# A change to a kernel

A Trainium2 kernel in Tile for eight cores. Each change is traced through the code before it is run; then its result is given, and at the end why.

## The inputs

From the reference program:

~~~python
kernel_name = 'mk_hybrid_d1_jaxref_r8_67dea5'
~~~

The reference program's inputs, by name, type and shape, before any split over the cores:

~~~text
L0_attn_a_x: bfloat16 [8, 512, 128]
L0_attn_a_Wi: bfloat16 [128, 512]
L0_attn_a_bi: bfloat16 [512]
L0_attn_a_Wx: bfloat16 [256, 384]
L0_attn_a_bx: bfloat16 [384]
L0_attn_a_Wdt: bfloat16 [64, 256]
L0_attn_a_bdt: bfloat16 [256]
L0_attn_a_A_log: bfloat16 [256, 64]
L0_attn_a_Dp: bfloat16 [256]
L0_attn_a_Wo: bfloat16 [256, 128]
L0_attn_a_bo: bfloat16 [128]
L0_attn_a_gamma: bfloat16 [128]
L0_attn_a_beta: bfloat16 [128]
L0_attn_b_Lambda_re: bfloat16 [64]
L0_attn_b_Lambda_im: bfloat16 [64]
L0_attn_b_B: bfloat16 [64, 128, 2]
L0_attn_b_C: bfloat16 [128, 64, 2]
L0_attn_b_D: bfloat16 [128]
L0_attn_b_log_step: bfloat16 [64, 1]
L0_ffn_Wg: bfloat16 [128, 8]
L0_ffn_W1: bfloat16 [8, 128, 256]
L0_ffn_W2: bfloat16 [8, 128, 256]
L0_ffn_W3: bfloat16 [8, 256, 128]
~~~

## The kernel

This version passes the check below.

~~~python
import math
import concourse.bass as bass
import concourse.tile as tile
from concourse import mybir
BF = mybir.dt.bfloat16
FP16 = mybir.dt.float16
F32 = mybir.dt.float32
I32 = mybir.dt.int32
ALU = mybir.AluOpType
ACT = mybir.ActivationFunctionType
L, D, DI, NS = 512, 128, 256, 64
NCH, CT = 4, 128
CHUNKS = ((0, 128), (128, 128), (256, 128), (384, 128))
SEG = 129
NAA = 4
UE = 16 * SEG
NE, HID = 8, 256
TWO_PI = 2.0 * math.pi
MAGIC = 12582912.0
def input_shard_spec():
    return {"L0_attn_a_x": (("core_a", "core_b", "hbm"), None, None)}
def kernel(tc, ins, outs):
    nc = tc.nc
    V, S, P, T, SY = nc.vector, nc.scalar, nc.gpsimd, nc.tensor, nc.sync
    g = {k[3:]: v for k, v in ins.items()}
    out = outs[0]
    from contextlib import ExitStack
    with ExitStack() as es, nc.allow_non_contiguous_dma(reason="small parameter loads"):
        cst = es.enter_context(tc.tile_pool(name="cst", bufs=1))
        big = es.enter_context(tc.tile_pool(name="big", bufs=2))
        dr = es.enter_context(tc.tile_pool(name="dr", bufs=1, space=bass.MemoryType.DRAM))
        psY = es.enter_context(tc.tile_pool(name="psY", bufs=2, space=bass.MemoryType.PSUM))
        psM = es.enter_context(tc.tile_pool(name="psM", bufs=6, space=bass.MemoryType.PSUM))
        def ct(shape, dt, name):
            return cst.tile(shape, dt, name=name)
        def mm_ps(shape=None, dt=F32):
            return psM.tile(shape or [128, 512], dt, name="psm")
        man = es.enter_context(tc.manual_schedule(engines={mybir.EngineType.Activation, mybir.EngineType.DVE,
                                                           mybir.EngineType.Pool, mybir.EngineType.PE, mybir.EngineType.SP}))
        x_sb = ct([128, NCH, D], BF, "x_sb")
        xr = g["attn_a_x"][0].rearrange("(c p) d -> p c d", p=128)
        wi = ct([128, 4 * 128], BF, "wi")
        wx = ct([128, 2, 384], BF, "wx")
        wdt = ct([64, DI], BF, "wdt")
        bi = ct([128, 4], BF, "bi")
        bx = ct([128, 3], BF, "bx")
        bxB = ct([64, 1], BF, "bxB")
        bdt = ct([128, 2], BF, "bdt")
        bdt2 = ct([128, 4], BF, "bdt2")
        dp = ct([128, 2], BF, "dp")
        alog = ct([128, 2, NS], BF, "alog")
        lp = ct([128, 3], BF, "lp")
        wo = ct([128, 2, D], BF, "wo")
        borow = ct([1, D], BF, "borow")
        gam = ct([128, D], BF, "gam")
        bet = ct([128, D], BF, "bet")
        dvec = ct([128, 1], BF, "dvec")
        w1 = ct([128, NE, HID], BF, "w1")
        w2 = ct([128, NE, HID], BF, "w2")
        w3 = ct([128, NE, 2, D], BF, "w3")
        wg = ct([128, NE], BF, "wg")
        bsb = ct([128, 2 * D], BF, "bsb")
        csb = ct([128, 2 * NS], BF, "csb")
        wof = ct([128, 2, D], F32, "wof")
        borf = ct([1, D], F32, "borf")
        onesf = ct([1, 128], F32, "onesf")
        def colvec(eng, t, src):
            eng.dma_start(out=t[:], in_=src[:].rearrange("(k p) -> p k", p=128))
        SY.dma_start(out=x_sb[:, 0:1, :], in_=xr[:, 0:1, :])
        S.dma_start(out=wi[:], in_=g["attn_a_Wi"][:, :])
        S.dma_start(out=wx[:], in_=g["attn_a_Wx"][:, :].rearrange("(k p) n -> p k n", p=128))
        colvec(SY, bi, g["attn_a_bi"])
        SY.dma_start(out=wdt[:], in_=g["attn_a_Wdt"][:, :])
        colvec(SY, bx, g["attn_a_bx"])
        colvec(SY, bdt, g["attn_a_bdt"])
        SY.dma_start(out=bxB[:], in_=g["attn_a_bx"][64:128].unsqueeze(1))
        for half in range(2):
            SY.dma_start(out=bdt2[64 * half:64 * half + 64, :], in_=g["attn_a_bdt"][:].rearrange("(b p) -> p b", p=64))
        SY.dma_start(out=x_sb[:, 1:4, :], in_=xr[:, 1:4, :])
        SY.dma_start(out=bet[:], in_=g["attn_a_beta"][:].unsqueeze(0).broadcast_to([128, D]))
        def tabs(name):
            S.preload_act_table_set(name)
        EXPT, SILU, SPLUS = "natural_log_exp_and_others", "silu_and_others", "softplus"
        ident = ct([128, 128], FP16, "ident")
        identf = ct([128, 128], F32, "identf")
        ones_f = ct([128, 128], BF, "ones_f")
        a_f = ct([128, 2, NS], F32, "a_f")
        DG0 = 32
        alog2 = ct([128, 4, NS], BF, "alog2")
        dgA = ct([128, 4, NS - DG0, 64], FP16, "dgA")
        dd = ct([128, 4, L], FP16, "dd")
        ident2 = ct([128, 64], FP16, "ident2")
        wdt2 = ct([64, 4, 2, 64], BF, "wdt2")
        V.memset(ones_f[:], 1.0)
        P.dma_start(out=alog[:], in_=g["attn_a_A_log"][:, :].rearrange("(h p) n -> p h n", p=128))
        P.affine_select(out=identf[:], in_=ones_f[:], pattern=[[-1, 128]], base=0, channel_multiplier=1,
                        compare_op=ALU.is_equal, fill=0.0)
        for half in range(2):
            P.dma_start(out=alog2[64 * half:64 * half + 64], in_=g["attn_a_A_log"][:, :].rearrange("(b p) n -> p b n", p=64))
        P.tensor_copy(out=ident[:], in_=identf[:])
        P.tensor_tensor(out=ident2[:], in0=ident[:, 0:64], in1=ident[:, 64:128], op=ALU.add)
        AAs = [ct([128, UE], F32, f"AA{i}") for i in range(NAA)]
        for a_ in AAs:
            P.memset(a_[:].rearrange("p (n t) -> p n t", t=SEG)[:, :, 0:1], 0.0)
        def sm(name, w=1):
            return ct([128, w], F32, "s5_" + name)
        lre, step, th, rho = sm("lre"), sm("step"), sm("th"), sm("rho")
        cs = sm("cs", 2)
        rrs = [sm("rr0"), sm("rr1")]
        xn = ct([128, NCH, D], F32, "xn")
        xb = ct([128, NCH, D], F32, "xb")
        delta = ct([128, 2, L], F32, "delta")
        u = ct([128, 2, L], F32, "u")
        g1 = ct([128, 2, L], F32, "g1")
        g2 = ct([128, 2, L], F32, "g2")
        bdram = dr.tile([NS, L], F32, name="bdram")
        outc = ct([128, NCH, D], BF, "outc")
        cy = ct([128, 2, NS], F32, "cy")
        xp = es.enter_context(tc.tile_pool(name="xp", bufs=3, reuse_waits="tile"))
        pro_es = ExitStack()
        pro = pro_es.enter_context(tc.tile_pool(name="pro", bufs=1))
        def pt(shape, dt, name):
            return pro.tile(shape, dt, name=name)
        mvs = pt([128, NCH, 2], F32, "mv")
        xnh = pt([128, L], FP16, "xnh")
        xnl = pt([128, L], FP16, "xnl")
        xs = pt([128, 2, L], F32, "xs")
        xsh = pt([128, 2, L], FP16, "xsh")
        xsl = pt([128, 2, L], FP16, "xsl")
        sres = pt([128, 2, L], F32, "sres")
        cf = pt([128, 2, L], F32, "cf")
        dB = pt([64, L], FP16, "dB")
        Bh = pt([64, CT], FP16, "Bh")
        Bl = pt([64, CT], FP16, "Bl")
        Bf = pt([64, L], F32, "Bf")
        eps = ct([128, 1], F32, "eps")
        V.memset(eps[:], 1e-5)
        def rstd(var, n):
            lv = xp.tile([128, n], F32, name=f"lv{n}")
            r = xp.tile([128, n], F32, name=f"rs{n}")
            S.activation(out=lv[:], in_=var, func=ACT.Ln, bias=eps[:])
            S.activation(out=r[:], in_=lv[:], func=ACT.Exp, scale=-0.5)
            return r
        def drain(*gs):
            for g_ in gs:
                for _ in g_:
                    pass
        def diag_build():
            a_2 = pt([128, 4, NS - DG0], F32, "a_2")
            a_hi = pt([128, 4, NS - DG0], FP16, "a_hi")
            a_s = pt([128, 4, NS - DG0], F32, "a_s")
            S.activation(out=a_2[:], in_=alog2[:, :, DG0:NS], func=ACT.Exp)
            yield
            P.tensor_scalar(out=a_2[:], in0=a_2[:], scalar1=-1.0, scalar2=-60000.0, op0=ALU.mult, op1=ALU.max)
            P.tensor_copy(out=a_hi[:], in_=a_2[:])
            P.tensor_copy(out=a_s[0:64], in_=a_hi[0:64])
            P.tensor_tensor(out=a_s[64:128], in0=a_2[64:128], in1=a_hi[64:128], op=ALU.subtract)
            yield
            W = 8
            for j in range(0, NS - DG0, W):
                for b in range(4):
                    P.tensor_tensor(out=dgA[:, b, j:j + W, :], in0=ident2[:].unsqueeze(1).broadcast_to([128, W, 64]),
                                    in1=a_s[:, b, j:j + W].unsqueeze(2).broadcast_to([128, W, 64]), op=ALU.mult)
                    if b % 2 == 1:
                        yield
        def p_inproj(blk, t0, n):
            ps = mm_ps([128, n])
            T.matmul(ps[:], wi[:, blk * 128:(blk + 1) * 128], xnh[:, t0:t0 + n], start=True, stop=False)
            T.matmul(ps[:], wi[:, blk * 128:(blk + 1) * 128], xnl[:, t0:t0 + n], start=False, stop=True)
            return ps
        def xdbl(lo, hi, t0, n):
            ps = mm_ps([128, n])
            i = 0
            for t_ in (xsh, xsl):
                for k in range(2):
                    T.matmul(ps[:hi - lo], wx[:, k, lo:hi], t_[:, k, t0:t0 + n], start=(i == 0), stop=(i == 3))
                    i += 1
            return ps
        def front(c0, n, extra_silu):
            t0, n_ = 128 * c0, 128 * n
            ts = slice(t0, t0 + n_)
            st = pt([128, n, 6], F32, f"st{c0}")
            for c in range(n):
                V.bn_stats(out=st[:, c, :], in_=x_sb[:, c0 + c, :])
            for c in range(n):
                V.bn_aggr(out=mvs[:, c0 + c, :], in_=st[:, c, :])
            if extra_silu:
                yield
            r = rstd(mvs[:, c0:c0 + n, 1], n)
            if extra_silu:
                yield
            else:
                S.activation(out=a_f[:], in_=alog[:], func=ACT.Exp)
                tabs(SILU)
            psT = mm_ps([128, n_])
            for c in range(n):
                V.tensor_scalar(out=xn[:, c0 + c, :], in0=x_sb[:, c0 + c, :], scalar1=mvs[:, c0 + c, 0:1], scalar2=r[:, c:c + 1],
                                op0=ALU.subtract, op1=ALU.mult)
                T.transpose(psT[:, c * 128:(c + 1) * 128], xn[:, c0 + c, :], identf[:])
            yield
            if extra_silu:
                S.activation(out=xnh[:, ts], in_=psT[:], func=ACT.Copy)
                yield
            else:
                V.tensor_copy(out=xnh[:, ts], in_=psT[:])
            V.tensor_tensor(out=xnl[:, ts], in0=psT[:], in1=xnh[:, ts], op=ALU.subtract)
            pss = [p_inproj(blk, t0, n_) for blk in range(2)]
            if not extra_silu:
                V.tensor_copy(out=wdt2[:], in_=wdt[:].rearrange("p (b m) -> p b m", b=4).unsqueeze(2).broadcast_to([64, 4, 2, 64]))
            yield
            if extra_silu:
                tabs(SILU)
            for blk in range(2):
                S.activation(out=xs[:, blk, ts], in_=pss[blk][:], func=ACT.Silu, bias=bi[:, blk:blk + 1])
            if extra_silu:
                for blk in range(2):
                    ps = p_inproj(2 + blk, 0, L)
                    S.activation(out=sres[:, blk, :], in_=ps[:], func=ACT.Silu, bias=bi[:, 2 + blk:3 + blk])
                for j in range(2):
                    S.activation(out=cs[:, j:j + 1], in_=rrs[j][:], func=ACT.Sin)
                tabs(EXPT)
            else:
                tabs(SPLUS)
            yield
            for blk in range(2):
                V.tensor_copy(out=xsh[:, blk, ts], in_=xs[:, blk, ts])
            for blk in range(2):
                V.tensor_tensor(out=xsl[:, blk, ts], in0=xs[:, blk, ts], in1=xsh[:, blk, ts], op=ALU.subtract)
            psd = xdbl(0, 64, t0, n_)
            psb = xdbl(64, 128, t0, n_)
            yield
            V.tensor_scalar(out=dB[:, ts], in0=psd[0:64, :], scalar1=bx[0:64, 0:1], scalar2=None, op0=ALU.add)
            S.activation(out=Bf[:, ts], in_=psb[0:64, :], func=ACT.Identity, bias=bxB[:])
            if not extra_silu:
                V.tensor_copy(out=Bh[:], in_=Bf[:, ts])
                V.tensor_tensor(out=Bl[:], in0=Bf[:, ts], in1=Bh[:], op=ALU.subtract)
            SY.dma_start(out=bdram[:, ts], in_=Bf[:, ts])
            psx = []
            for h in range(2):
                ps = mm_ps([128, n_])
                T.matmul(ps[:], wdt[:, h * 128:(h + 1) * 128], dB[:, ts], start=True, stop=True)
                psx.append(ps)
            if extra_silu:
                tabs(SPLUS)
            for h in range(2):
                S.activation(out=delta[:, h, ts], in_=psx[h][:], func=ACT.Softplus, bias=bdt[:, h:h + 1])
            for b in range(4):
                ps = mm_ps([128, n_])
                T.matmul(ps[:], wdt2[:, b].rearrange("p r m -> p (r m)"), dB[:, ts], start=True, stop=True)
                S.activation(out=dd[:, b, ts], in_=ps[:], func=ACT.Softplus, bias=bdt2[:, b:b + 1])
            tabs(EXPT)
            yield
            if extra_silu:
                yield
            for h in range(2):
                V.tensor_tensor(out=u[:, h, ts], in0=delta[:, h, ts], in1=xs[:, h, ts], op=ALU.mult)
        def late_loads():
            colvec(SY, dp, g["attn_a_Dp"])
            for half in range(2):
                ps_ = slice(64 * half, 64 * half + 64)
                SY.dma_start(out=lp[ps_, 0:1], in_=g["attn_b_Lambda_re"][:].unsqueeze(1))
                SY.dma_start(out=lp[ps_, 1:2], in_=g["attn_b_Lambda_im"][:].unsqueeze(1))
                SY.dma_start(out=lp[ps_, 2:3], in_=g["attn_b_log_step"][:, :])
            SY.dma_start(out=gam[:], in_=g["attn_a_gamma"][:].unsqueeze(0).broadcast_to([128, D]))
            SY.dma_start(out=dvec[:], in_=g["attn_b_D"][:].unsqueeze(1))
            SY.dma_start(out=borow[:], in_=g["attn_a_bo"][:].unsqueeze(0))
            SY.dma_start(out=wo[:], in_=g["attn_a_Wo"][:, :].rearrange("(k p) n -> p k n", p=128))
            for half in range(2):
                ps_ = slice(64 * half, 64 * half + 64)
                SY.dma_start(out=bsb[ps_, :], in_=g["attn_b_B"][:, :, :].rearrange("p h r -> p (h r)"))
            SY.dma_start(out=csb[:], in_=g["attn_b_C"][:, :, :].rearrange("h p r -> h (p r)"))
            SY.dma_start(out=wg[:], in_=g["ffn_Wg"][:, :])
        def w_loads():
            SY.dma_start(out=w1[:], in_=g["ffn_W1"][:, :, :].rearrange("e c h -> c e h"))
            SY.dma_start(out=w2[:], in_=g["ffn_W2"][:, :, :].rearrange("e c h -> c e h"))
            SY.dma_start(out=w3[:], in_=g["ffn_W3"][:, :, :].rearrange("e (b p) c -> p e b c", p=128))
        def angles():
            P.tensor_scalar(out=lre[:], in0=lp[:, 0:1], scalar1=-1e-4, scalar2=None, op0=ALU.min)
            S.activation(out=step[:], in_=lp[:, 2:3], func=ACT.Exp)
            yield
            S.activation(out=rho[:], in_=lre[:], func=ACT.Exp, scale=step[:])
            P.tensor_tensor(out=th[:], in0=lp[:, 1:2], in1=step[:], op=ALU.mult)
            for j, off in ((0, 0.25), (1, 0.0)):
                kk, rr = sm(f"kk{j}"), rrs[j]
                P.tensor_scalar(out=kk[:], in0=th[:], scalar1=1.0 / TWO_PI, scalar2=off, op0=ALU.mult, op1=ALU.add)
                P.tensor_scalar(out=kk[:], in0=kk[:], scalar1=MAGIC, scalar2=None, op0=ALU.add)
                P.tensor_scalar(out=kk[:], in0=kk[:], scalar1=-MAGIC, scalar2=None, op0=ALU.add)
                P.tensor_scalar(out=rr[:], in0=th[:], scalar1=off * TWO_PI, scalar2=None, op0=ALU.add)
                P.tensor_scalar(out=kk[:], in0=kk[:], scalar1=-TWO_PI, scalar2=None, op0=ALU.mult)
                P.tensor_tensor(out=rr[:], in0=rr[:], in1=kk[:], op=ALU.add)
                P.tensor_scalar(out=rr[:], in0=rr[:], scalar1=3.1415925, scalar2=-3.1415925, op0=ALU.min, op1=ALU.max)
        def late_prologue():
            for h in range(2):
                ps = xdbl(128 + 128 * h, 256 + 128 * h, 0, L)
                yield
                S.activation(out=cf[:, h, :], in_=ps[:], func=ACT.Identity, bias=bx[:, 1 + h:2 + h])
            yield
            for h in range(2):
                P.tensor_tensor(out=g1[:, h, :], in0=cf[:, h, :], in1=sres[:, h, :], op=ALU.mult)
                yield
            for h in range(2):
                V.scalar_tensor_tensor(out=g2[:, h, :], in0=xs[:, h, :], scalar=dp[:, h:h + 1], in1=sres[:, h, :],
                                       op0=ALU.mult, op1=ALU.mult)
                yield
            P.tensor_tensor(out=xb[:], in0=x_sb[:], in1=bet[:].unsqueeze(1).broadcast_to([128, NCH, D]), op=ALU.add)
            P.tensor_copy(out=wof[:], in_=wo[:])
            P.tensor_copy(out=borf[:], in_=borow[:])
            P.memset(onesf[:], 1.0)
        ubs, hhs, bosd, ypd, X = {}, {}, {}, {}, {}
        units = []
        for ci, (t0, n_) in enumerate(CHUNKS):
            nq = UE // (n_ + 1)
            for q in range(NS // nq):
                for h in range(2):
                    units.append((ci, t0, n_, nq, q * nq, h))
        NU = len(units)
        first_of = {}
        for i, x_ in enumerate(units):
            first_of.setdefault(x_[0], i)
        def v3(t, n_):
            return t[:].rearrange("p (n t) -> p n t", t=SEG)
        def bos_load(qi):
            ci, t0, n_, nq, n0, h = units[qi]
            t = big.tile([128, nq, n_], F32, name="bos")
            SY.dma_start(out=t[:], in_=bdram[n0:n0 + nq, t0:t0 + n_].unsqueeze(0).broadcast_to([128, nq, n_]))
            bosd[ci, n0] = t
        def halfrange(s):
            qi, p = s // 2, s % 2
            nq = units[qi][3]
            return qi, p, range(p * nq // 2, (p + 1) * nq // 2)
        def exps(s):
            if s >= 2 * NU:
                return
            qi, p, jr = halfrange(s)
            ci, t0, n_, nq, n0, h = units[qi]
            AA = AAs[qi % NAA]
            if n0 >= (DG0 if ci == 0 else 48):
                for j in range(jr[0], jr[-1] + 1, 4):
                    pe = mm_ps([128, 4, CT])
                    for m in range(4):
                        for s2 in range(2):
                            T.matmul(pe[64 * s2:64 * s2 + 64, m, :], dgA[:, 2 * h + s2, n0 - DG0 + j + m, :], dd[:, 2 * h + s2, t0:t0 + n_],
                                     start=True, stop=True)
                    S.activation(out=v3(AA, n_)[:, j:j + 4, 1:SEG], in_=pe[:], func=ACT.Exp)
                return
            for j in jr:
                S.activation(out=v3(AA, n_)[:, j, 1:SEG], in_=delta[:, h, t0:t0 + n_], func=ACT.Exp, scale=a_f[:, h, n0 + j:n0 + j + 1])
        bps = []
        def bcast_first():
            for j in range(4):
                ps = mm_ps([128, 4, 128])
                for m in range(4):
                    n = 4 * j + m
                    T.matmul(ps[:, m, :], ident[0:64, n:n + 1].broadcast_to([64, 128]), Bh[:], start=True, stop=False)
                    T.matmul(ps[:, m, :], ident[0:64, n:n + 1].broadcast_to([64, 128]), Bl[:], start=False, stop=True)
                bps.append(ps)
        def ubm(s):
            if s >= 2 * NU:
                return
            qi, p, jr = halfrange(s)
            ci, t0, n_, nq, n0, h = units[qi]
            if p == 0:
                ubs[qi] = big.tile([128, UE], F32, name="ub")
            ub = ubs[qi]
            uu = u[:, h, t0:t0 + n_].unsqueeze(1)
            a, b = jr[0], jr[-1] + 1
            if qi < 2:
                for j in range(2 * p, 2 * p + 2):
                    V.tensor_tensor(out=v3(ub, n_)[:, 4 * j:4 * j + 4, 1:SEG], in0=bps[j][:], in1=uu.broadcast_to([128, 4, n_]), op=ALU.mult)
            else:
                (V if qi < 3 else P).tensor_tensor(out=v3(ub, n_)[:, a:b, 1:SEG], in0=bosd[ci, n0][:, a:b, :], in1=uu.broadcast_to([128, b - a, n_]), op=ALU.mult)
            if p == 0:
                if ci > 0:
                    P.tensor_copy(out=v3(ub, n_)[:, :, 0], in_=cy[:, h, n0:n0 + nq])
                else:
                    (V if qi < 4 else P).memset(v3(ub, n_)[:, :, 0:1], 0.0)
        def scan(s, part=0, parts=1):
            qi, p, jr = halfrange(s)
            ci, t0, n_, nq, n0, h = units[qi]
            if p == 0 and part == 0:
                hhs[qi] = big.tile([128, UE], F32, name="hh")
            hh = hhs[qi]
            w = UE // 2 // parts
            sl = slice(p * UE // 2 + part * w, p * UE // 2 + (part + 1) * w)
            V.tensor_tensor_scan(out=hh[:, sl], data0=AAs[qi % NAA][:, sl], data1=ubs[qi][:, sl], initial=0.0, op0=ALU.mult, op1=ALU.add)
        def ymm(s, part=0, parts=1):
            if s < 0:
                return
            qi, p, jr = halfrange(s)
            ci, t0, n_, nq, n0, h = units[qi]
            hh = hhs[qi]
            a, b = jr[0], jr[-1] + 1
            k_ = len(jr) // parts
            jr = jr[part * k_:(part + 1) * k_]
            first = first_of[ci] == qi and p == 0 and part == 0
            last = p == 1 and (qi + 1 == NU or units[qi + 1][0] != ci)
            if first:
                yp = psY.tile([128, 2, 128], F32, name="yp")
                for k in range(n_ // 128):
                    ypd[t0 // 128 + k] = (yp, 128 * k)
            ypt = ypd[t0 // 128][0]
            if ci < NCH - 1 and p == 1 and part == parts - 1:
                P.tensor_copy(out=cy[:, h, n0:n0 + nq], in_=v3(hh, n_)[:, :, n_])
            for n in jr:
                T.matmul(ypt[:, h, 0:n_], identf[:], v3(hh, n_)[:, n, 1:SEG], start=(first and n == 0), stop=(last and n == nq - 1))
        def s5_consts(G):
            COS = ct([128, L], F32, "COS")
            SIN = ct([128, L], F32, "SIN")
            dgD = ct([128, 128], F32, "dgD")
            rho_t = ct([128, CT], F32, "rho_t")
            bbT = ct([128, 2, 128], F32, "bbT")
            ccT = ct([128, 2, 128], F32, "ccT")
            X["s5"] = (COS, SIN, bbT, ccT, dgD, rho_t)
            G.memset(COS[:, 0:1], 1.0)
            G.memset(SIN[:, 0:1], 0.0)
            cc = ct([128, 10, 2], F32, "s5_cc")
            G.tensor_copy(out=cc[:, 0, :], in_=cs[:])
            tq = ct([128, 2, 256], F32, "s5t")
            t3 = ct([128, 2], F32, "s5s")
            n_ = 1
            for k in range(9):
                ck, sk = cc[:, k, 0:1], cc[:, k, 1:2]
                S.activation(out=tq[:, 0, :n_], in_=SIN[:, :n_], func=ACT.Copy, scale=sk)
                S.activation(out=tq[:, 1, :n_], in_=COS[:, :n_], func=ACT.Copy, scale=sk)
                V.tensor_tensor(out=t3[:], in0=cc[:, k, :], in1=sk.broadcast_to([128, 2]), op=ALU.mult)
                yield
                V.scalar_tensor_tensor(out=COS[:, n_:2 * n_], in0=COS[:, :n_], scalar=ck, in1=tq[:, 0, :n_], op0=ALU.mult, op1=ALU.subtract)
                V.scalar_tensor_tensor(out=SIN[:, n_:2 * n_], in0=SIN[:, :n_], scalar=ck, in1=tq[:, 1, :n_], op0=ALU.mult, op1=ALU.add)
                V.scalar_tensor_tensor(out=cc[:, k + 1, 0:1], in0=ck, scalar=ck, in1=t3[:, 1:2], op0=ALU.mult, op1=ALU.subtract)
                V.tensor_tensor(out=cc[:, k + 1, 1:2], in0=t3[:, 0:1], in1=t3[:, 0:1], op=ALU.add)
                n_ *= 2
                yield
            fre, fim, nr, ni, den, t_ = sm("fre"), sm("fim"), sm("nr"), sm("ni"), sm("den"), sm("t_")
            lim = sm("lim")
            G.tensor_copy(out=lim[:], in_=lp[:, 1:2])
            G.tensor_tensor(out=nr[:], in0=cs[:, 0:1], in1=rho[:], op=ALU.mult)
            G.tensor_scalar(out=nr[:], in0=nr[:], scalar1=-1.0, scalar2=None, op0=ALU.add)
            G.tensor_tensor(out=ni[:], in0=cs[:, 1:2], in1=rho[:], op=ALU.mult)
            G.tensor_tensor(out=den[:], in0=lre[:], in1=lre[:], op=ALU.mult)
            G.tensor_tensor(out=t_[:], in0=lim[:], in1=lim[:], op=ALU.mult)
            G.tensor_tensor(out=den[:], in0=den[:], in1=t_[:], op=ALU.add)
            yield
            V.reciprocal(out=den[:], in_=den[:])
            yield
            t2 = sm("t2")
            G.tensor_tensor(out=t_[:], in0=ni[:], in1=lim[:], op=ALU.mult)
            G.tensor_tensor(out=t2[:], in0=nr[:], in1=lre[:], op=ALU.mult)
            G.tensor_tensor(out=fre[:], in0=t2[:], in1=t_[:], op=ALU.add)
            G.tensor_tensor(out=fre[:], in0=fre[:], in1=den[:], op=ALU.mult)
            G.tensor_tensor(out=t_[:], in0=nr[:], in1=lim[:], op=ALU.mult)
            G.tensor_tensor(out=t2[:], in0=ni[:], in1=lre[:], op=ALU.mult)
            G.tensor_tensor(out=fim[:], in0=t2[:], in1=t_[:], op=ALU.subtract)
            G.tensor_tensor(out=fim[:], in0=fim[:], in1=den[:], op=ALU.mult)
            co = ct([128, 4], F32, "s5_co")
            for ps_, cols in ((slice(0, 64), (fre, (fim, -1.0), fim, fre)), (slice(64, 128), (fim, fre, (fre, -1.0), fim))):
                for j, it in enumerate(cols):
                    if isinstance(it, tuple):
                        G.tensor_scalar(out=co[ps_, j:j + 1], in0=it[0][ps_, :], scalar1=it[1], scalar2=None, op0=ALU.mult)
                    else:
                        G.tensor_copy(out=co[ps_, j:j + 1], in_=it[ps_, :])
            yield
            b3 = bsb[:].rearrange("p (h r) -> p h r", r=2)
            psbb = mm_ps([128, 2, 128])
            bbs = []
            for j in range(2):
                t1 = ct([128, D], F32, f"s5b{j}")
                bb = ct([128, D], F32, f"s5bb{j}")
                V.tensor_scalar(out=t1[:], in0=b3[:, :, 0], scalar1=co[:, 2 * j:2 * j + 1], scalar2=None, op0=ALU.mult)
                V.scalar_tensor_tensor(out=bb[:], in0=b3[:, :, 1], scalar=co[:, 2 * j + 1:2 * j + 2], in1=t1[:], op0=ALU.mult, op1=ALU.add)
                T.transpose(psbb[:, j, :], bb[:], identf[:])
            yield
            yield
            V.tensor_copy(out=bbT[:], in_=psbb[:])
            c3 = csb[:].rearrange("h (p r) -> h p r", r=2)
            c2 = ct([128, 2, 2, NS], F32, "c2")
            G.tensor_copy(out=c2[:, 0, 0, :], in_=c3[:, :, 0])
            G.tensor_scalar(out=c2[:, 0, 1, :], in0=c3[:, :, 1], scalar1=-1.0, scalar2=None, op0=ALU.mult)
            G.tensor_copy(out=c2[:, 1, 0, :], in_=c2[:, 0, 1, :])
            G.tensor_scalar(out=c2[:, 1, 1, :], in0=c3[:, :, 0], scalar1=-1.0, scalar2=None, op0=ALU.mult)
            pscc = mm_ps([128, 2, 128])
            for j in range(2):
                T.transpose(pscc[:, j, :], c2[:, j].rearrange("p a n -> p (a n)"), identf[:])
            V.tensor_scalar(out=dgD[:], in0=identf[:], scalar1=dvec[:], scalar2=None, op0=ALU.mult)
            P.tensor_copy(out=rho_t[:], in_=rho[:].broadcast_to([128, CT]))
            yield
            yield
            V.tensor_copy(out=ccT[:], in_=pscc[:])
        def chain(cs_, E, late=False):
            nc_ = len(cs_)
            R = range(nc_)
            def wt(shape, dt, name):
                return [wk.tile(shape, dt, name=f"{name}{i}") for i in R]
            def xt(shape, dt, name):
                return [xp.tile(shape, dt, name=f"{name}{i}") for i in R]
            def stats(ts_):
                mv = xp.tile([128, nc_, 2], F32, name=f"mv_{nc_}")
                st = wk.tile([128, nc_, 6], F32, name=f"st_{nc_}")
                for i in R:
                    V.bn_stats(out=st[:, i, :], in_=ts_[i][:])
                for i in R:
                    V.bn_aggr(out=mv[:, i, :], in_=st[:, i, :])
                return mv
            def norm(ts_, mv, r, name):
                o = wt([128, D], F32, name)
                for i in R:
                    V.tensor_scalar(out=o[i][:], in0=ts_[i][:], scalar1=mv[:, i, 0:1], scalar2=r[:, i:i + 1], op0=ALU.subtract, op1=ALU.mult)
                return o
            def tsl(i):
                return slice(cs_[i] * CT, (cs_[i] + 1) * CT)
            y1 = wt([128, 2, CT], F32, "y1")
            for i in R:
                yp, off = ypd[cs_[i]]
                V.tensor_tensor(out=y1[i][:], in0=yp[:, :, off:off + 128], in1=g1[:, :, tsl(i)], op=ALU.mult)
            yield
            for i in R:
                E.tensor_tensor(out=y1[i][:], in0=y1[i][:], in1=g2[:, :, tsl(i)], op=ALU.add)
            pz = [mm_ps([128, D]) for i in R]
            for i in R:
                T.matmul(pz[i][:], onesf[:], borf[:], start=True, stop=False)
                for h in range(2):
                    T.matmul(pz[i][:], y1[i][:, h, :], wof[:, h, :], start=False, stop=(h == 1))
            yield
            yield
            z = xt([128, D], F32, "z")
            for i in R:
                V.tensor_tensor(out=z[i][:], in0=pz[i][:], in1=xn[:, cs_[i], :], op=ALU.add)
            mv = stats(z)
            yield
            r = rstd(mv[:, :, 1], nc_)
            if E is P:
                yield
            zn = norm(z, mv, r, "zn")
            yield
            x1 = xt([128, D], F32, "x1")
            for i in R:
                E.tensor_tensor(out=zn[i][:], in0=zn[i][:], in1=gam[:], op=ALU.mult)
                E.tensor_tensor(out=x1[i][:], in0=zn[i][:], in1=xb[:, cs_[i], :], op=ALU.add)
            yield
            X[cs_[0], 1] = x1
            mv = stats(x1)
            yield
            def ffn(xin, mv, k):
                r = rstd(mv[:, :, 1], nc_)
                tail = E is V
                if tail:
                    tabs(SILU)
                if E is P:
                    yield
                xf = norm(xin, mv, r, "xf")
                pst = [mm_ps([128, 128]) for i in R]
                for i in R:
                    T.transpose(pst[i][:], xf[i][:], identf[:])
                yield
                xh, xl = xt([128, 128], FP16, "xh"), xt([128, 128], FP16, "xl")
                for i in R:
                    V.tensor_copy(out=xh[i][:], in_=pst[i][:])
                    V.tensor_tensor(out=xl[i][:], in0=pst[i][:], in1=xh[i][:], op=ALU.subtract)
                psl = mm_ps([128, 2, NE])
                for i in R:
                    T.matmul(psl[:, i, :], xh[i][:], wg[:], start=(i == 0), stop=False)
                    T.matmul(psl[:, i, :], xl[i][:], wg[:], start=False, stop=(i == nc_ - 1))
                yield
                m8, lgm = xt([128, 8], F32, "m8"), xt([128, NE], F32, "lgm")
                th_, em, hd, wv = wt([128, NE], F32, "th"), xt([128, NE], F32, "em"), xt([128, 1], F32, "hd"), xt([128, NE], F32, "wv")
                V.max(out=m8[0][:], in_=psl[:, 0, :])
                V.tensor_scalar(out=lgm[0][:], in0=psl[:, 0, :], scalar1=m8[0][:, 0:1], scalar2=None, op0=ALU.subtract)
                V.tensor_scalar(out=hd[0][:], in0=m8[0][:, 0:1], scalar1=m8[0][:, 1:2], scalar2=0.5, op0=ALU.subtract, op1=ALU.mult)
                V.tensor_scalar(out=em[0][:], in0=psl[:, 0, :], scalar1=m8[0][:, 1:2], scalar2=0.5, op0=ALU.is_ge, op1=ALU.mult)
                def gate():
                    S.activation(out=th_[0][:], in_=lgm[0][:], func=ACT.Tanh, bias=hd[0][:])
                def weights():
                    V.scalar_tensor_tensor(out=wv[0][:], in0=th_[0][:], scalar=1.0, in1=em[0][:], op0=ALU.add, op1=ALU.mult)
                def mmj(w_, j):
                    pg = mm_ps()
                    for m in range(4):
                        e, b = 2 * j + m // 2, m % 2
                        T.matmul(pg[:, m * 128:(m + 1) * 128], w_[:, e, b * 128:(b + 1) * 128], xh[0][:], start=True, stop=(k == 3))
                        if k == 1:
                            T.matmul(pg[:, m * 128:(m + 1) * 128], w_[:, e, b * 128:(b + 1) * 128], xl[0][:], start=False, stop=True)
                    return pg
                if not tail:
                    hs_ = [mmj(w1, j) for j in range(4)]
                hid = wt([128, NE, 2, 128], FP16, "hid")
                se = wt([128, NE, D], FP16, "se")
                pso = {}
                i = 0
                def silu(j, psh):
                    if late and k == 3:
                        if j == 0:
                            X["shl"] = big.tile([128, 16, CT], F32, name="bos")
                        t = X["shl"][:, 4 * j:4 * j + 4, :].rearrange("p a t -> p (a t)")
                    else:
                        t = w1p.tile([128, 512], F32, name=f"sh{j}")[:]
                    S.activation(out=t, in_=psh[:], func=ACT.Silu)
                    return t
                def fin(j, t, psg):
                    V.tensor_tensor(out=hid[0][:, 2 * j:2 * j + 2].rearrange("p e b t -> p (e b t)"), in0=psg[:], in1=t, op=ALU.mult)
                def w3pair(j):
                    pe_ = mm_ps([128, 2, D])
                    for m in range(2):
                        for b in range(2):
                            T.matmul(pe_[:, m, :], hid[0][:, 2 * j + m, b, :], w3[:, 2 * j + m, b, :], start=(b == 0), stop=(b == 1))
                    return pe_
                def wspair(j, pe_):
                    t = se[0][:, 2 * j:2 * j + 2, :]
                    if j % 2 == 1:
                        V.tensor_tensor(out=t, in0=pe_[:], in1=wv[0][:, 2 * j:2 * j + 2].unsqueeze(2).broadcast_to([128, 2, D]), op=ALU.mult)
                    else:
                        for m in range(2):
                            S.activation(out=t[:, m, :], in_=pe_[:, m, :], func=ACT.Copy, scale=wv[0][:, 2 * j + m:2 * j + m + 1])
                def accpair(j):
                    if j == 0:
                        pso[0] = mm_ps([128, D])
                    for m in range(2):
                        T.matmul(pso[0][:], ident[:], se[0][:, 2 * j + m, :], start=(j == 0 and m == 0), stop=(j == 3 and m == 1))
                def w3mm(j):
                    pe_ = mm_ps([128, 4, D])
                    for m in range(4):
                        for b in range(2):
                            T.matmul(pe_[:, m, :], hid[0][:, 4 * j + m, b, :], w3[:, 4 * j + m, b, :], start=(b == 0), stop=(b == 1))
                    return pe_
                def wscale(j, pe_):
                    for m in range(4):
                        e = 4 * j + m
                        S.activation(out=se[0][:, e, :], in_=pe_[:, m, :], func=ACT.Copy, scale=wv[0][:, e:e + 1])
                def accmm(j):
                    if j == 0:
                        pso[0] = mm_ps([128, D])
                    for m in range(4):
                        e = 4 * j + m
                        T.matmul(pso[0][:], ident[:], se[0][:, e, :], start=(e == 0), stop=(e == NE - 1))
                if tail:
                    h0, g0 = mmj(w1, 0), mmj(w2, 0)
                    t0_ = silu(0, h0)
                    h1, g1_ = mmj(w1, 1), mmj(w2, 1)
                    t1_ = silu(1, h1)
                    gate()
                    fin(0, t0_, g0)
                    h2, g2_ = mmj(w1, 2), mmj(w2, 2)
                    t2_ = silu(2, h2)
                    fin(1, t1_, g1_)
                    weights()
                    h3, g3_ = mmj(w1, 3), mmj(w2, 3)
                    t3_ = silu(3, h3)
                    p0 = w3pair(0)
                    wspair(0, p0)
                    p1 = w3pair(1)
                    fin(2, t2_, g2_)
                    fin(3, t3_, g3_)
                    wspair(1, p1)
                    p2 = w3pair(2)
                    wspair(2, p2)
                    p3 = w3pair(3)
                    wspair(3, p3)
                    for j in range(4):
                        accpair(j)
                    if k == 1:
                        tabs(EXPT)
                else:
                    yield
                    inside = late and k == 3
                    if not inside:
                        tabs(SILU)
                    gate()
                    ts_ = [silu(j, hs_[j]) for j in range(4)]
                    if not inside:
                        tabs(EXPT)
                    if late and k == 3:
                        yield
                        gs = [mmj(w2, j) for j in range(2)]
                        yield
                        weights()
                        fin(0, ts_[0], gs[0])
                        gs.append(mmj(w2, 2))
                        yield
                        fin(1, ts_[1], gs[1])
                        gs.append(mmj(w2, 3))
                        pa = w3mm(0)
                        yield
                        fin(2, ts_[2], gs[2])
                        yield
                        fin(3, ts_[3], gs[3])
                        pb = w3mm(1)
                        yield
                        wscale(0, pa)
                        yield
                        V.tensor_tensor(out=se[0][:, 4:8, :], in0=pb[:], in1=wv[0][:, 4:8].unsqueeze(2).broadcast_to([128, 4, D]), op=ALU.mult)
                        yield
                        accmm(0)
                        accmm(1)
                        yield
                        V.tensor_tensor(out=outc[:, cs_[0], :], in0=pso[0][:], in1=xin[0][:], op=ALU.add)
                        return
                    gs = [mmj(w2, j) for j in range(2)]
                    yield
                    yield
                    weights()
                    for j in range(2):
                        fin(j, ts_[j], gs[j])
                    gs += [mmj(w2, j) for j in range(2, 4)]
                    pa = w3mm(0)
                    yield
                    for j in range(2, 4):
                        fin(j, ts_[j], gs[j])
                    wscale(0, pa)
                    pb = w3mm(1)
                    accmm(0)
                    yield
                    wscale(1, pb)
                    accmm(1)
                yield
                for i in R:
                    c = cs_[i]
                    if k == 1:
                        X[c, 2] = xp.tile([128, D], F32, name=f"x2{i}")
                        V.tensor_tensor(out=X[c, 2][:], in0=pso[i][:], in1=xin[i][:], op=ALU.add)
                    else:
                        V.tensor_tensor(out=outc[:, c, :], in0=pso[i][:], in1=xin[i][:], op=ALU.add)
            yield from ffn(x1, mv, 1)
            x2 = [X[c, 2] for c in cs_]
            mv = stats(x2)
            yield
            COS, SIN, bbT, ccT, dgD, rho_t = X["s5"]
            r = rstd(mv[:, :, 1], nc_)
            if E is P:
                yield
            un = norm(x2, mv, r, "un")
            pst = [mm_ps([128, 128]) for i in R]
            for i in R:
                T.transpose(pst[i][:], un[i][:], identf[:])
            yield
            unT = wt([128, 128], F32, "unT")
            for i in R:
                if E is P:
                    S.activation(out=unT[i][:], in_=pst[i][:], func=ACT.Copy)
                else:
                    V.tensor_copy(out=unT[i][:], in_=pst[i][:])
            psv = [mm_ps([128, 2, CT]) for i in R]
            for i in R:
                for j in range(2):
                    T.matmul(psv[i][:, j, :], bbT[:, j, :], unT[i][:], start=True, stop=True)
            yield
            v1, v2 = wt([128, CT], F32, "v1"), wt([128, CT], F32, "v2")
            for i in R:
                V.tensor_tensor(out=v1[i][:], in0=psv[i][:, 0, :], in1=COS[:, tsl(i)], op=ALU.mult)
                V.tensor_tensor(out=v2[i][:], in0=psv[i][:, 1, :], in1=SIN[:, tsl(i)], op=ALU.mult)
            yield
            for i in R:
                E.tensor_tensor(out=v1[i][:], in0=v1[i][:], in1=v2[i][:], op=ALU.add)
            yield
            zc = wt([128, 2, CT], F32, "zc")
            for i in R:
                zz = xp.tile([128, CT], F32, name="zz")
                V.tensor_tensor_scan(out=zz[:], data0=rho_t[:], data1=v1[i][:],
                                     initial=(0.0 if cs_[i] == 0 else X["zz"][:, CT - 1:CT]), op0=ALU.mult, op1=ALU.add)
                X["zz"] = zz
                P.tensor_tensor(out=zc[i][:, 0, :], in0=zz[:], in1=COS[:, tsl(i)], op=ALU.mult)
                E.tensor_tensor(out=zc[i][:, 1, :], in0=zz[:], in1=SIN[:, tsl(i)], op=ALU.mult)
            psy = [mm_ps([128, D]) for i in R]
            for i in R:
                T.matmul(psy[i][:], unT[i][:], dgD[:], start=True, stop=False)
                for j in range(2):
                    T.matmul(psy[i][:], zc[i][:, j, :], ccT[:, j, :], start=False, stop=(j == 1))
            yield
            yield
            x3 = xt([128, D], F32, "x3")
            for i in R:
                V.tensor_tensor(out=x3[i][:], in0=psy[i][:], in1=x2[i][:], op=ALU.add)
            mv = stats(x3)
            yield
            yield from ffn(x3, mv, 3)
        gens = []
        def advance(newest=False):
            for g_ in list(gens[-1:] if newest else gens):
                try:
                    next(g_)
                except StopIteration:
                    gens.remove(g_)
        tabs(EXPT)
        drain(front(0, 1, False))
        drain(diag_build())
        V.tensor_scalar(out=a_f[:], in0=a_f[:], scalar1=-1.0, scalar2=-60000.0, op0=ALU.mult, op1=ALU.max)
        bcast_first()
        bos_load(2)
        ubm(0)
        exps(0)
        late_loads()
        ubm(1)
        exps(1)
        bos_load(4)
        w_loads()
        def second():
            yield from front(1, 3, True)
            yield from late_prologue()
        starts = {1: [second], 4: [angles], 10: [lambda: s5_consts(P)], 17: [lambda: chain([0], P)], 33: [lambda: chain([1], P)], 49: [lambda: chain([2], P, True)]}
        for s_ in range(2 * NU):
            if s_ == 15:
                pro_es.close()
                w1p = es.enter_context(tc.tile_pool(name="w1p", bufs=1, reuse_waits="tile"))
                wk = es.enter_context(tc.tile_pool(name="wk", bufs=2, reuse_waits="tile"))
            for mk in starts.get(s_, []):
                gens.append(mk())
            advance()
            if s_ == 0:
                for k_ in range(2, 4):
                    exps(k_)
            exps(s_ + 4)
            if s_ + 2 >= 6:
                ubm(s_ + 2)
            if s_ < 48:
                scan(s_)
                if s_ < 4:
                    ubm(s_ + 2)
            else:
                scan(s_, 0, 2)
                ymm(s_ - 1, 1, 2)
                if 48 < s_ < 63:
                    advance(True)
                scan(s_, 1, 2)
                ymm(s_, 0, 2)
            if s_ < 48:
                ymm(s_ - 1)
                if s_ == 47:
                    ymm(47, 0, 2)
            if s_ % 4 == 2 and s_ >= 6 and s_ // 2 + 3 < NU:
                bos_load(s_ // 2 + 3)
        ymm(2 * NU - 1, 1, 2)
        ca, cb = gens
        c3 = chain([3], V)
        def run(order):
            for ch in order.split():
                if ch[0] == "W":
                    ps = mm_ps()
                    for _ in range(int(ch[1:])):
                        T.matmul(ps[:], wi[:, 0:128], wi[:], start=True, stop=True)
                    continue
                g_ = {"A": ca, "B": cb, "C": c3}[ch[0]]
                for _ in range(int(ch[1:] or 1)):
                    next(g_, None)
        run("A2 C2 A C2 B C3 A C B A W1 C W1")
        every = ct([128, 8, 2, D], BF, "every")
        every2 = ct([128, 8, D], BF, "every2")
        every3 = ct([128, 8, D], BF, "every3")
        with tc.collective(replica_groups=[list(range(8))], shared_outs=[every[:], every2[:], every3[:]], sems=3) as ccx:
            r0, r1, r2 = ccx.sems
            ccx.remote_dma_broadcast_einops(every[:].rearrange("p r c d -> p r (c d)"), outc[:, 0:2, :].rearrange("p c d -> p (c d)"),
                                            remote_sem=r0, repeat="R p f -> S p R f")
            run("C C B W2 C B C B2 C C C2 B B W4 C B C B C B")
            ccx.remote_dma_broadcast_einops(every2[:], outc[:, 2, :], remote_sem=r1, repeat="R p f -> S p R f")
            drain(c3)
            ccx.remote_dma_broadcast_einops(every3[:], outc[:, 3, :], remote_sem=r2, repeat="R p f -> S p R f")
            ccx.wait_inc(r0, 16, acquire=[every[:]])
            ccx.wait_inc(r1, 16, acquire=[every2[:]])
            ccx.wait_inc(r2, 16, acquire=[every3[:]])
        for r in range(8):
            SY.dma_start(out=out[r].rearrange("(c p) d -> p c d", p=128)[:, 0:2, :], in_=every[:, r])
        for r in range(2):
            SY.dma_start(out=out[4 * r:4 * r + 4, 256:384, :].rearrange("r p d -> p r d"), in_=every2[:, 4 * r:4 * r + 4, :])
        for r in range(2):
            S.dma_start(out=out[4 * r:4 * r + 4, 384:512, :].rearrange("r p d -> p r d"), in_=every3[:, 4 * r:4 * r + 4, :])
~~~

## The check

Each version is built for the chip and then run in the instruction-level simulator with its race detector on. The run must end, and the outputs must be finite and agree with the reference within bounds. A version can fail by a data race, a semaphore race, a deadlock, NaN or inf, wrong values, a read of memory that it has not written, or a refusal by the build. The simulator fills memory that was never written with NaN and refuses most reads of bytes that still belong to an earlier tile. Tile gives a tile its slot at its first write; tiles of one tag take their slots in the order in which the code first writes them, while other ready work may be reordered; a deadlock over slots is found when the kernel is built. The race detector takes semaphore waits and drains, with what follows from them, as order. Queue order serves between TensorE's matmuls and transposes, except in the row-tile case below; on another engine it does not order a compute instruction's write after an earlier compute instruction's read, whatever the distance. It also counts as data races, when nothing orders them, two engines on one PSUM bank and 32-partition quadrant, reads included; two matmuls from different row tiles of one tiling mode into one bank and quadrant; and two Pool instructions in which different Q7 cores both read or both write the same 16 partitions, the cores being counted from each operand's start partition. A wait on an engine's compute instruction covers its earlier compute instructions. Most reads of SBUF or PSUM bytes last written under another tensor's name are refused, padding included.

## Change 1, to the kernel above

~~~diff
--- before.py
+++ after.py
@@ -184,8 +184,6 @@
                 V.bn_stats(out=st[:, c, :], in_=x_sb[:, c0 + c, :])
             for c in range(n):
                 V.bn_aggr(out=mvs[:, c0 + c, :], in_=st[:, c, :])
-            if extra_silu:
-                yield
             r = rstd(mvs[:, c0:c0 + n, 1], n)
             if extra_silu:
                 yield
~~~

### Trace

1. The diff has one hunk, in `front`: the `if extra_silu: yield` between the `bn_aggr` loop and `r = rstd(...)` goes. No buffer, shape, tag or semaphore is edited. Only `front(1, 3, True)` takes that branch, so every later segment of `second` runs one trip of the `s_` loop earlier. Places that may feel the shift: the activation tables, the `psm` ring of 6 banks, and data from another generator, namely `rrs` from `angles`.

2. Segment numbering. `starts = {1: [second], 4: [angles], ...}`, and `advance()` takes one `next` on each of `list(gens)` in insertion order, so `second` runs ahead of `angles` in every trip they share.
   Before: s=1 stats, 2 `rstd`, 3 transposes, 4 `xnh`, 5 `xnl` and `pss`, 6 the SILU segment, 7 `xsh`/`xsl`/`psd`/`psb`.
   After: s=1 stats and `rstd`, 2 transposes, 3 `xnh`, 4 `xnl` and `pss`, 5 the SILU segment, 6 `xsh` and so on.

3. Is `rstd` legal at s=1? `S.activation(... func=ACT.Ln ...)` and `ACT.Exp` need the EXPT set. The drained `front(0, 1, False)` ends with `tabs(EXPT)`, and what Activation gets between there and s=1 is `Exp` from `diag_build` and `exps`. The table is right. `mvs[:, 1:4, 1]` is written by the `bn_aggr` calls just above, and Tile tracks that dependency.

4. Does the `psm` ring still turn? `bcast_first` takes 4 banks; their last readers are in `ubm(2)` and `ubm(3)`, emitted at s=0 after `scan(0)` and at s=1 after `scan(1)`. `psT` is now taken at s=2, after those reads, and is last read at s=4 by `xnl`. At s=4 the two `pss` tiles are taken, then `exps(8)` (qi=4, n0=32, so the matmul path) takes two `pe` tiles, each read by its own Activation `Exp`. At s=5 `pss` is read first, then two `p_inproj` tiles are each read at once. At s=6 `psd` and `psb` are held over the two `pe` tiles of `exps(10)`: four of six. No cycle appears.

5. What does the SILU segment read? `xs` comes from `pss` and `bi`; `sres` from `p_inproj(2 + blk, 0, L)`, whose `xnh` and `xnl` columns 0..127 came from the first front and 128..511 from s=3 and s=4. Those are written. Then comes
   `for j in range(2): S.activation(out=cs[:, j:j + 1], in_=rrs[j][:], func=ACT.Sin)`.
   Who writes `rrs[j]`, and when?

6. The only writers are in `angles`, after its `yield`: first `P.tensor_scalar(out=rr[:], in0=th[:], ...)` with `rr = rrs[j]`, then the `ALU.add` and the min/max clamp. The first segment of `angles`, at s=4, does `lre` and `step` only. The second, with `rho`, `th`, `kk` and `rr`, is its next `next`, at s=5.
   Before the change: written at s=5, read by `Sin` at s=6. After: at s=5 `advance()` visits `second` first, which emits the `Sin` reads, and only then `angles`, which emits the first write of `rr0` and `rr1`. The read precedes the first write by a place in the list.

7. Could something earlier fill them? `rrs = [sm("rr0"), sm("rr1")]` only calls `tile()`; a slot is given at first write, and no memset of them is printed. Could Tile move the Pool writes ahead of the read? Dependencies follow the order in which the code issues accesses, so the later write becomes a write-after-read behind `Sin`, not its producer. The schedule is manual for Activation and Pool as well, which fixes only each engine's own order; it is this dependency that keeps the write behind `Sin`.

8. Remaining places. `late_prologue` runs one trip earlier, but reads `dp`, `bet`, `wo` and `borow`, queued by `late_loads` before the loop, and `sres`, `xs` and `g1` in its own order. `u` and `delta` of chunks 1 to 3 only become ready sooner. `s5_consts` reads `cs` from s=10; its order holds, though its contents would be bad. The `pro` pool closes at s=15, after an earlier end of `second`.

9. Weighing: tables, banks and the other operands hold. One fault is certain on every schedule: at trip 5 `Sin` reads `rr0` and `rr1`, which nothing has yet written. NaN in `cs` would spread through COS and SIN, but the unwritten read is met first, in the build or at that instruction. The forecast is a failure as a read of never-written memory.

Verdict before the run: it reads memory that it has not written, or goes out of bounds (chance of passing: 3 in 100).

### Result

The version read memory that it had not written, or went out of bounds.

~~~text
concourse.bass_interp.WorkerFailure: Worker process crashed during simulation: 1 (exit code 1), 2 (exit code 1), 3 (exit code 1), 4 (exit code 1), 5 (exit code 1), 6 (exit code 1), 7 (exit code 1), 8 (exit code 1)
Worker 1 raised RuntimeError: Attempt to read data for sbuf tensor s5_rr0_177 (id: 50) accessed memory that's uninitialized
(The other workers' errors are in this exception's `raised`, and on stderr.)
~~~

## Trying a fix

Step 6 found it: the unwritten tensor `s5_rr0_177` in Worker 1's message is `rrs[0]`, read by `Sin` at trip 5 before `angles` writes it. A repair must issue that write first; starting `angles` at trip 3 does so and keeps the removed `yield` out.

~~~diff
--- before.py
+++ after.py
@@ -791,5 +791,5 @@
             yield from front(1, 3, True)
             yield from late_prologue()
-        starts = {1: [second], 4: [angles], 10: [lambda: s5_consts(P)], 17: [lambda: chain([0], P)], 33: [lambda: chain([1], P)], 49: [lambda: chain([2], P, True)]}
+        starts = {1: [second], 3: [angles], 10: [lambda: s5_consts(P)], 17: [lambda: chain([0], P)], 33: [lambda: chain([1], P)], 49: [lambda: chain([2], P, True)]}
         for s_ in range(2 * NU):
             if s_ == 15:
~~~

`angles` now runs at trips 3 and 4, so `rr0` and `rr1` are written before `Sin` at trip 5. Its input `lp` is queued before the loop, and both `Exp` calls come before `tabs(SILU)`, under EXPT. No tile or `psm` bank is added. The remaining risk is a fault of the earlier `front` segments that the crash hid; the bank counts and the order of the `bdram` transfers show none. Chance of passing: 93 in 100.

The patched version passed the check.

The run confirms that starting `angles` at trip 3 puts the first writes of `rr0` and `rr1` at trip 4, ahead of `Sin` at trip 5; the patched version was not run on a chip. The patch cures the fault. All of the change is kept, and the cost is only that the work of `angles` is issued one trip sooner. `cs` has its first reader at trip 10, so no other place needs mending.

## Why change 1 failed

Tile takes dependencies from the order in which the code issues accesses, so a write issued after a read cannot become its producer. The rule comes from the code's order and the message. Before the change the removed `yield` held the SILU segment at trip 6, one trip behind the writes. A chip would be harmed: `Sin` would take whatever bytes lay there, and `cs` feeds `COS` and `SIN`.

The trace in hindsight. The forecast was right. Step 6 decided it, with the trip count of step 2, and step 7 closed the escape by an earlier writer. Step 8 is false in three side remarks that do not touch the verdict: `bet` is not queued by `late_loads` but by the `SY.dma_start(out=bet[:], ...)` among the first loads, still before the loop; `late_prologue` writes `g1` and does not read it; and `second` ends at trip 16 after the change (17 before), so the `pro` pool closes at trip 15 before that end, not after it. Step 9 left open whether the build or the instruction would object; the workers raised it during simulation. Step 4's finding of no cycle is borne out: a deadlock over slots is found when the kernel is built, and the failing version reached the simulation. The patched version passed with `second` still one trip early, so the rest of the shift was harmless once `angles` moved too.

To carry over. When a `yield` is added to or removed from a generator that is stepped in turn with others, recount the trip of each later segment. Check that every read of a tile shared with another generator is still issued after the write that it needs, and before any later overwrite; within one trip, the place in the list decides.
